# A change to a kernel

A Trainium2 kernel in raw Bass. Each change is traced through the code before it is run; then its result is given, and at the end why.

## The inputs

From the reference program:

~~~python
kernel_name = 'mk_macaron_d1_jaxref_r8_a25a58'
~~~

The reference program's inputs, by name, type and shape:

~~~text
L0_attn_x: float32 [16, 256, 128]
L0_attn_Wq: float32 [128, 128]
L0_attn_Wk: float32 [128, 128]
L0_attn_Wv: float32 [128, 128]
L0_attn_Wo: float32 [128, 128]
L0_ffn_Wr: float32 [128, 8]
L0_ffn_br: float32 [8]
L0_ffn_W1: float32 [8, 128, 512]
L0_ffn_b1: float32 [8, 512]
L0_ffn_W2: float32 [8, 512, 128]
L0_ffn_b2: float32 [8, 128]
~~~

## The kernel

This version passes the check below. Parts that the changes do not touch are left out, as marked.

~~~python
from contextlib import ExitStack
import concourse.bass as bass
from concourse import mybir
ALU = mybir.AluOpType
ACT = mybir.ActivationFunctionType
AX = mybir.AxisListType
F32 = mybir.dt.float32
F16 = mybir.dt.float16
BF16 = mybir.dt.bfloat16
I32 = mybir.dt.int32
P = 128
WSCALE = 64.0
# ... lines 13 to 15 left out
def macaron_kernel(nc, x, Wq, Wk, Wv, Wo, Wr, br, W1, b1, W2, b2, out):
    B, S, D = x.shape
    E, _, H = W1.shape
    NT = B * S // P
    EB = (E - 1).bit_length()
    HC = H // P
    SLOT_T = 2 * P
    SH = SLOT_T // P
    TOPK = 2
    TILES = B * S * TOPK // SLOT_T + E - 1
    REGION = B * S + SLOT_T
    AHEAD = 4
    PAIRS = (TILES - AHEAD) // 2
    HD, NH, WIN = 8, 16, 16
    HP, HG = 4, 4
    QB = 32
    NQ = S // QB
    NT_B = S // P
# ... lines 34 to 39 stand in the diff
    SLOTS = 9
    x_v = x.rearrange("b s d -> (b s) d").rearrange("(n p) d -> p n d", p=P)
    out_v = out.rearrange("b s d -> (b s) d").rearrange("(n p) d -> p n d", p=P)
    with ExitStack() as ctx:
        def sb(name, shape, dt=F32):
            return ctx.enter_context(nc.sbuf_tensor(name, shape, dt))
        def sem(name):
            return ctx.enter_context(nc.semaphore(name))
        xres = sb("xres", [P, NT, D])
# ... lines 49 to 59 left out
        ident = sb("ident", [P, P])
        before = sb("before", [P, P], F16)
        ones16 = sb("ones16", [P, P], F16)
        tie = sb("tie", [P, E])
        region0 = sb("region0", [P, E])
# ... lines 65 to 72 stand in the diff
        guess = sb("guess", [P, NT], I32)
        lg, lg2, eq = (sb(n, [P, W[0], E]) for n in ("lg", "lg2", "eq"))
        one = sb("one", [P, TOPK, NT, E])
# ... lines 76 to 105 stand in the diff
        y = banks[4:6]
        gT = banks[6:8]
        O_N, S0_AT, MT_AT, LG_AT, PX_AT = NT_B * HG * HP * (HD + 1), 288, 320, 352, 384
# ... lines 109 to 135 left out
        past, past_w = (prob[:, k * 16:k * 16 + 16, :].rearrange("p n c -> p (n c)")[:, 0:TILES * E]
# ... lines 137 to 159 left out
        s_const = sem("s_const")
        s_setup = sem("s_setup")
        s_w1h, s_w2h, s_wl = sem("s_w1h"), sem("s_w2h"), sem("s_wl")
        ln_chain, ln_done = sem("ln_chain"), sem("ln_done")
        pT_full, xT_done = sem("pT_full"), sem("xT_done")
        lg_full, route_chain, delta_done, both_done, e2_done = (
            sem(n) for n in ("lg_full", "route_chain", "delta_done", "both_done", "e2_done"))
        px_full, place_chain, slot_done = sem("px_full"), sem("place_chain"), sem("slot_done")
        scattered = [sem(f"scattered{u}") for u in range(2)]
        gsum_chain, gsum_done, gsT_full, gsT_done, b2_full, b2_done, b2s_done = (
            sem(n) for n in ("gsum_chain", "gsum_done", "gsT_full", "gsT_done", "b2_full", "b2_done", "b2s_done"))
        table_chain, table_done, padded = sem("table_chain"), sem("table_done"), sem("padded")
        loaded, stored = [sem(f"loaded{u}") for u in range(2)], [sem(f"stored{u}") for u in range(2)]
        gT_full, gh_done, gl_done = sem("gT_full"), sem("gh_done"), sem("gl_done")
# ... lines 174 to 183 stand in the diff
            sem(n) for n in ("pj_full", "hi_done", "qk_done", "vb_done", "vp_done", "bd_done"))
        sc_full, mx_done, mxd_done, sub_done, exp_done, pt_done = (
            sem(n) for n in ("sc_full", "mx_done", "mxd_done", "sub_done", "exp_done", "pt_done"))
        gs_full, gneg_done, gexp_done, g_chain, p0_done, p0T_full, p0T_done, go_full, gm_done = (
            sem(n) for n in ("gs_full", "gneg_done", "gexp_done", "g_chain", "p0_done", "p0T_full", "p0T_done",
                             "go_full", "gm_done"))
        o_full, mg_chain, dd_done, ee_done, mden_done, mrec_done, att_done = (
            sem(n) for n in ("o_full", "mg_chain", "dd_done", "ee_done", "mden_done", "mrec_done", "att_done"))
        atT_full, atT_done, wo_full, res_done = (sem(n) for n in ("atT_full", "atT_done", "wo_full", "res_done"))
        aTr_done = sem("aTr_done")
        signs_chain, lack_done, ob_done, beside = (
            sem(n) for n in ("signs_chain", "lack_done", "ob_done", "beside"))
        NEWTON = 3
        MG_LINKS = 5
# ... lines 198 to 207 stand in the diff
            link(nc.vector.tensor_tensor(dif[:, :], stats[:, :, 1], stats[:, :, 4], ALU.subtract))
            link(nc.vector.tensor_tensor(var[:, :], stats[:, :, 2], stats[:, :, 5], ALU.add))
# ... lines 210 to 232 left out
        def batches(eng, step):
            def some(i):
                step(i, 1 - i % 2, *(0 <= i + n < B for n in (2, 1, 0, -1, -2)))
            for i in range(-2, 3):
                some(i)
            with eng.Fori(0, (B - 5) // 2) as pair:
                step(3 + pair * 2, 0, True, True, True, True, True)
                step(4 + pair * 2, 1, True, True, True, True, True)
            for i in range(3 + (B - 5) // 2 * 2, B + 2):
                some(i)
        def par(i, odd):
            return i % 2 if isinstance(i, int) else 1 - odd
        def route_beats(beat):
            for k in range(UNITS[0] + 3):
                beat(k, k % 2)
# ... lines 248 to 254 stand in the diff
            with eng.Fori(1, PAIRS) as pair:
                step(pair * 2, 0, AHEAD)
                step(pair * 2 + 1, 1, AHEAD)
            for t in range(2 * PAIRS, TILES):
                step(t, t % 2, min(AHEAD, TILES - 1 - t))
        def pairs_ahead(eng, step):
            with eng.Fori(0, B // 2 - 1) as pair:
                step(pair)
            step(B // 2 - 1)
        def unit_pairs(eng, step):
# ... lines 265 to 271 stand in the diff
        def wait_some(eng, s, value):
            if not (isinstance(value, int) and value <= 0):
                eng.wait_ge(s, value)
        @block.sync
        def _(sp):
            for k in range(4):
                n = NT // 4
                sp.dma_start(xres[:, k * n:(k + 1) * n, :], x_v[:, k * n:(k + 1) * n, :]).then_inc(s_x[k], 16)
            sp.dma_start(wr[:, :], Wr).then_inc(s_r, 16)
            sp.dma_start(br_bc[:, :], br[None, :].broadcast_to([P, E])).then_inc(s_r, 16)
            sp.dma_start(b2s[:, :], b2).then_inc(s_r, 16)
            sp.dma_start(w1f[:, :, :], W1.rearrange("e d h -> d e h")).then_inc(s_w, 16)
            sp.dma_start(w2f[:, :, :, :], W2.rearrange("e (j p) d -> p e j d", p=P)).then_inc(s_w, 16)
            sp.dma_start(b1n[:, :], b1.rearrange("e (j p) -> (e j) p", p=P)).then_inc(s_w, 16)
            for k, w in enumerate((Wq, Wk, Wv, Wo)):
                sp.dma_start(wnat[:, k, :], w).then_inc(s_w, 16)
            def rows(table, n, top):
                return nc.values_load_multi_w_load_instructions(table, engines=(mybir.EngineType.SP,), min_val=0,
                                                                max_val=top)[1]
# ... lines 291 to 299 stand in the diff
                    sp.wait_ge(scattered[u], scattered_by(ffn, UNITS[ffn] + u, u))
                pads = rows(pad_row[0:1, :], E, E * REGION - SLOT_T)
                first = rows(tab_row[0:1, 0:AHEAD], AHEAD, E * REGION - SLOT_T)
                for row in pads:
                    sp.dma_start(xs[bass.ds(row, SLOT_T), :].rearrange("(s p) d -> p s d", p=P), zeros[:, :, :]
                                 ).then_inc(padded, 16)
                sp.wait_ge(padded, 16 * E * (ffn + 1))
# ... lines 307 to 326 stand in the diff
            nc.gpsimd.memset(ident[:, :], 0.0).then_inc(s_setup, 1)
            nc.gpsimd.iota(tie[:, :], [[-1, E]], base=E, channel_multiplier=0,
                           allow_small_or_imprecise_dtypes=True).then_inc(s_const, 1)
            pool.wait_ge(s_setup, 1)
            nc.gpsimd.affine_select(out=ident[:, :], in_=ident[:, :], compare_op=ALU.not_equal, fill=1.0, base=0,
                                    pattern=[[-1, P]], channel_multiplier=1).then_inc(s_const, 1)
            for a, v in ((ones16, 1.0), (before, 1.0), (tri_e, 1.0), (zeros, 0.0)):
                nc.gpsimd.memset(a[:], v).then_inc(s_setup, 1)
            pool.wait_ge(s_setup, 5)
            nc.gpsimd.affine_select(out=before[:, :], in_=before[:, :], compare_op=ALU.is_ge, fill=0.0, base=-1,
# ... lines 337 to 342 stand in the diff
                           allow_small_or_imprecise_dtypes=True).then_inc(s_const, 1)
            nc.gpsimd.iota(tile_no[:, :], [[1, TILES]], base=0, channel_multiplier=0,
                           allow_small_or_imprecise_dtypes=True).then_inc(s_const, 1)
# ... lines 346 to 363 left out
            for j in range(HP):
# ... lines 365 to 367 left out
                for base, step, mult in ((0, 1, -1), (2 * WIN, -1, 1)):
                    settle(nc.gpsimd.affine_select(out=maskb[sj, :, :], in_=maskb[sj, :, :], compare_op=ALU.is_ge,
                                                   fill=NOT_SEEN, base=base, pattern=[[0, NQ], [step, 2 * QB]],
                                                   channel_multiplier=mult))
            for base, step in ((-WIN - 1, 1), (S - 1 + WIN, -1)):
                settle(nc.gpsimd.affine_select(out=maskb[:, :, :], in_=maskb[:, :, :], compare_op=ALU.is_ge,
                                               fill=NOT_SEEN, base=base, pattern=[[step * QB, NQ], [step, 2 * QB]],
                                               channel_multiplier=0))
# ... lines 376 to 382 stand in the diff
                for u in range(2):
                    settle(nc.gpsimd.memset(vbd[sj, u, :, :, j, HD], 1.0))
                settle(nc.gpsimd.tensor_copy(fold[sj, :], ident[sj, sj]))
            nc.gpsimd.memset(row_bit[:, :], 0).then_inc(masks_done, 1)
            def attention_step(i, odd, fetch, project, middle, finish, route):
                if finish:
                    pool.wait_ge(ob_done, i)
                    nc.gpsimd.tensor_tensor(ahead[:, :], o_sb[:, S0_AT:S0_AT + NM], o_sb[:, MT_AT:MT_AT + NM],
                                            ALU.subtract).then_inc(dd_done, 1)
                if project:
                    pool.wait_ge(aT_done, i + 2)
                    if middle:
                        pool.wait_ge(pj_full, SLOTS * (i + 1))
                    nc.gpsimd.tensor_tensor(
                        aTr[:, :, :, :],
                        aT[:, :].rearrange("p (q k) -> p q k", k=QB)[:, :, None, :].broadcast_to([P, NQ + 1, HP, QB]),
                        ones[:, :, None, None].broadcast_to([P, NQ + 1, HP, QB]), ALU.mult).then_inc(aTr_done, 1)
                if finish:
                    merge(i - 1, 1 - par(i, odd))
                if middle:
                    pool.wait_ge(mx_done, i + 1)
                    if finish:
                        pool.wait_ge(o_full, i)
                    nc.gpsimd.tensor_tensor(
                        mxd[:, :, :, :], mx[:, :, :].rearrange("p g q -> p q g")[:, :, :, None].broadcast_to([P, NQ, HG, HP]),
                        strip[:, None, None, :].broadcast_to([P, NQ, HG, HP]), ALU.mult).then_inc(mxd_done, 1)
                if project:
                    u = 1 - par(i, odd)
                    pool.wait_ge(qk_done, 6 * (i + 1) + 6)
                    nc.gpsimd.tensor_tensor(k0[:, u, :, :], krow[:, u, :, WIN:WIN + 1].broadcast_to([P, HG, HP]),
# ... lines 413 to 420 stand in the diff
                k = [b * MG_LINKS]
                def link(ins):
                    ins.then_inc(mg_chain, 1)
                    k[0] = k[0] + 1
# ... lines 425 to 445 left out
                nc.gpsimd.tensor_tensor(att[:, :, :], att[:, :, :], t2[:, :, :], ALU.add).then_inc(att_done, 1)
            def wait_ahead_of_dma(s, value, c, nth):
                pool.wait_ge(carried[c], nth + 1)
                pool.wait_ge(s, value)
# ... lines 450 to 493 stand in the diff
                act.wait_ge(s_w, 16 * N_W)
                nc.scalar.activation(w1h[:, :, :], w1f[:, :, :], ACT.Copy, scale=WSCALE).then_inc(s_w1h, 1)
                nc.scalar.activation(w2h[:, :, :, :], w2f[:, :, :, :], ACT.Copy, scale=WSCALE).then_inc(s_w2h, 1)
            def turn_weights():
                act.wait_ge(b1_full, 1)
                nc.scalar.copy(b1T[:, :], gT[1][:, 0:E * HC]).then_inc(b1_done, 1)
# ... lines 500 to 508 left out
            def attention_step(i, odd, fetch, project, middle, finish, route):
                b = i + 1
                if finish:
                    act.wait_ge(p0T_full, i)
                    nc.scalar.copy(g_pT[:, :, :], gb[:, 256:256 + 2 * NH].rearrange("p (t h) -> p t h", t=2)
                                   ).then_inc(p0T_done, 1)
                if finish:
                    act.wait_ge(o_full, i)
                    nc.scalar.copy(o_sb[:, :], ob[:, 0:MT_AT + NM]).then_inc(ob_done, 1)
                if project:
                    act.wait_ge(aT_full, b + 1)
                    nc.scalar.copy(aT[:, WIN:WIN + S], pj[0][:, 0:S]).then_inc(aT_done, 1)
                if finish:
                    act.wait_ge(dd_done, i)
                    nc.scalar.activation(dd[:, 0, :], ahead[:, :], ACT.Relu)
                    nc.scalar.activation(dd[:, 1, :], ahead[:, :], ACT.Relu, scale=-1.0).then_inc(lack_done, 1)
                    act.wait_ge(lack_done, i)
                    nc.scalar.activation(ee[:, :, :], dd[:, :, :], ACT.Exp, scale=-1.0).then_inc(ee_done, 1)
                if middle:
                    for h in range(2):
                        act.wait_ge(sub_done, 2 * i + h + 1)
                        half = prob[:, 16 * h:16 * h + 16, :]
                        nc.scalar.activation(half, half, ACT.Exp).then_inc(exp_done, 1)
                if project:
                    for k in (1, 2):
                        act.wait_ge(pj_full, SLOTS * b + k)
# ... lines 535 to 540 stand in the diff
                        nc.scalar.copy(hi_k[:, k - 3, :], slots[k][:, 0:PADS]).then_inc(hi_done, 1)
                    values(b, 1 - par(i, odd), finish)
                if middle:
                    act.wait_ge(gneg_done, i + 1)
                    nc.scalar.activation(g_exp[:, :], gb[0:NH, 0:S], ACT.Exp, bias=g_neg[:, 0:1], scale=1.0,
# ... lines 546 to 551 stand in the diff
                for k in range(7, 10):
# ... lines 553 to 566 left out
            def turned_output(i):
                act.wait_ge(atT_full, i)
                nc.scalar.copy(atT[:, 1:S], pj[0][:, 1:S])
                nc.scalar.copy(atT[:, 0:1], pj[0][:, S:S + 1]).then_inc(atT_done, 1)
            def route_x(ffn, m, u, bank):
                act.wait_ge(pT_full, BASE[ffn] + m + 1)
                n = W[ffn] * P
                nc.scalar.copy(xT[:, u, 0:n], bank[:, 0:n]).then_inc(xT_done, 1)
            def route_e(ffn, m, u):
# ... lines 576 to 594 stand in the diff
                for j in range(HC):
                    if j % 2 == 0:
                        act.wait_ge(z_full, 2 * step + j // 2 + 1)
                    if j == 0:
                        wait_some(act, rl0_done, step - 1)
                        wait_some(act, rl1_done, step - 1)
                    ins = nc.scalar.activation(r[:, u, j, :], z[2 * u + j // 2][:, (j % 2) * SLOT_T:(j % 2 + 1) * SLOT_T],
                                               ACT.Relu, bias=b1_t[:, bass.ds(t, 1), j], scale=1.0 / WSCALE)
                    if j % 2:
# ... lines 604 to 621 stand in the diff
                if ffn == 0:
                    batches(act, attention_step)
# ... lines 624 to 628 left out
        def _(dve):
# ... lines 630 to 647 left out
                def link(ins):
                    ins.then_inc(ln_chain, 1)
                    k[0] = k[0] + 1
# ... lines 651 to 656 left out
            def normalise(out, c, at):
                return nc.vector.tensor_scalar(out, xres[:, bass.ds(c, 1), :], mean[:, at:at + 1], rstd[:, at:at + 1],
                                               ALU.subtract, ALU.mult)
# ... lines 660 to 663 left out
            def first_stats():
                for t in range(NT):
                    if t % (NT // 4) == 0:
                        dve.wait_ge(s_x[t // (NT // 4)], 16)
# ... lines 668 to 679 stand in the diff
                    last = batch_stats(m, NT_B)
                if route and project:
# ... lines 682 to 689 left out
                if route:
# ... lines 691 to 697 stand in the diff
                if not (isinstance(i, int) and i == 0):
# ... lines 699 to 712 left out
            def queries_keys(b, u):
                for k in range(1, 7):
# ... lines 715 to 721 left out
                    nc.vector.scalar_tensor_tensor(out=out_rows, in0=high, scalar=neg[:, 0:1], in1=slots[k][:, 0:n],
                                                   op0=ALU.mult, op1=ALU.add).then_inc(qk_done, 1)
            def attention_step(i, odd, fetch, project, middle, finish, route):
# ... lines 725 to 732 stand in the diff
                    softmax_in(i)
                if finish:
                    dve.wait_ge(mden_done, i)
                    nc.vector.reciprocal(mrec[:, :], mden[:, :]).then_inc(mrec_done, 1)
                    dve.wait_ge(go_full, i)
                    nc.vector.tensor_tensor(g_out[:, :], gb[0:NH, 288:288 + D], headrow[:, :], ALU.mult).then_inc(gm_done, 1)
                if middle:
                    if finish:
                        dve.wait_ge(o_full, i)
                    for h in range(2):
                        dve.wait_ge(exp_done, 2 * i + h + 1)
                        nc.vector.transpose(probT[:, 16 * h:16 * h + 16, :, :].rearrange("p n a q -> p (n a q)"),
                                            prob[:, 16 * h:16 * h + 16, :].rearrange("p n c -> p (n c)")).then_inc(pt_done, 1)
                if project:
                    queries_keys(b, 1 - par(i, odd))
                if route:
                    choose(1, i - 2, par(i, odd), ob[:, LG_AT:LG_AT + W[1] * E])
                if middle:
                    dve.wait_ge(gs_full, i + 1)
                    nc.vector.tensor_reduce(g_neg[:, :], gb[0:NH, 0:S], AX.X, ALU.max, negate=True).then_inc(gneg_done, 1)
                if route:
                    assign(1, i - 2, par(i, odd), ob[:, PX_AT:PX_AT + (W[1] + 1) * E])
                if middle:
                    dve.wait_ge(gexp_done, i + 1)
                    nc.vector.reciprocal(g_rec[:, :], g_sum[:, :]).then_inc(g_chain, 1)
                    dve.wait_ge(g_chain, i + 1)
                    if finish:
                        dve.wait_ge(p0T_full, i)
                    nc.vector.tensor_scalar(g_prob[:, :], g_exp[:, :], g_rec[:, 0:1], None, ALU.mult).then_inc(p0_done, 1)
                if finish:
                    dve.wait_ge(wo_full, i)
                    xr = xres[:, bass.ds((i - 1) * NT_B, NT_B), :]
                    nc.vector.tensor_tensor(xr, xr, pj[1][:, 0:S].rearrange("p (t d) -> p t d", t=NT_B),
                                            ALU.add).then_inc(res_done, 1)
# ... lines 767 to 769 left out
                def link(ins):
                    ins.then_inc(route_chain, 1)
                    k[0] = k[0] + 1
                    dve.wait_ge(route_chain, k[0])
# ... lines 774 to 795 left out
            def assign(ffn, m, u, px):
                n, w = BASE[ffn] + m, W[ffn]
                k = [n * PLACE_LINKS]
                def link(ins):
                    ins.then_inc(place_chain, 1)
                    k[0] = k[0] + 1
                def settle():
                    dve.wait_ge(place_chain, k[0])
                at = bass.ds(m * w, w)
# ... lines 805 to 825 left out
            def gate_sums(ffn, m):
                n, w = BASE[ffn] + m, W[ffn]
                at = bass.ds(m * w, w)
# ... lines 829 to 837 left out
            def add_b2(ffn, m):
                n, w = BASE[ffn] + m, W[ffn]
                dve.wait_ge(b2_full, n + 1)
                xr = xres[:, bass.ds(m * w, w), :]
# ... lines 842 to 854 left out
            def tile_table(ffn):
                k = [ffn * TABLE_LINKS]
                def link(ins):
                    ins.then_inc(table_chain, 1)
                    k[0] = k[0] + 1
                    dve.wait_ge(table_chain, k[0])
                V = nc.vector
# ... lines 862 to 874 left out
                link(V.tensor_scalar(t_ok[:, :], past[:, :, E - 1], -1.0, 1.0, ALU.mult, ALU.add))
                link(V.tensor_tensor(t_sum[:, :], tile_no[:, :], t_sum[:, :], ALU.subtract))
# ... lines 877 to 883 stand in the diff
                    link(V.scalar_tensor_tensor(out=t_pack[:, 0:TILES - k_], in0=t_e[:, k_:TILES],
                                                scalar=float(1 << EB * k_), in1=t_pack[:, 0:TILES - k_],
                                                op0=ALU.mult, op1=ALU.add))
                V.tensor_copy(tab_e[:, :], t_pack[0:1, :])
                V.tensor_copy(pad_row[:, :], taken[0:1, :]).then_inc(table_done, 1)
# ... lines 889 to 895 left out
                V.tensor_reduce(b1_t[:, :, :], b1_w[:, :, :, :], AX.X, ALU.add).then_inc(b1t_done, 1)
                if ffn == 0:
# ... lines 898 to 916 stand in the diff
                nc.vector.tensor_tensor(gl[:, u, :], gT[u][:, 0:SLOT_T], gh[:, u, :], ALU.subtract).then_inc(gl_done, 1)
            def split_r(step, u):
# ... lines 919 to 957 stand in the diff
                            batch_stats(other, NT_B).then_inc(beside, 1)
                        dve.wait_ge(add_chain, n + 1)
                last.then_inc(added, 1)
                dve.wait_ge(added, n + 1)
            first_stats()
            for k in range(2):
# ... lines 964 to 970 stand in the diff
            route_beats(route_beat)
# ... lines 972 to 979 left out
            def add_pair(pair):
                for u in range(2):
# ... lines 982 to 984 left out
                        gate_sums(1, m + 1)
# ... lines 986 to 996 stand in the diff
            def turn_weights():
                pe.wait_ge(s_w, 16 * N_W)
                pe.wait_ge(b2_done, UNITS[0])
                nc.tensor.transpose(gT[1][:, 0:E * HC], b1n[:, :], ident[0:E * HC, 0:E * HC]).then_inc(b1_full, 1)
# ... lines 1001 to 1017 left out
            def attention_step(i, odd, fetch, project, middle, finish, route):
# ... lines 1019 to 1096 left out
            def weigh(b, u):
# ... lines 1098 to 1104 left out
                for t in range(NT_B):
                    for g in range(HG):
                        at = S0_AT + t * NH + g * HP
# ... lines 1108 to 1117 left out
                for q in range(NQ):
                    for g in range(HG):
                        j, t = q % (P // QB), q // (P // QB)
                        at = (t * HG + g) * HP * (HD + 1)
# ... lines 1122 to 1157 left out
                                                    wvT[:, :], start=True, stop=True)
                    last.then_inc(pj_full, 1)
# ... lines 1160 to 1166 stand in the diff
                for t in range(W[ffn]):
                    last = nc.tensor.matmul(logits[:, t * E:(t + 1) * E], xT[:, u, t * P:(t + 1) * P], wr[:, :],
                                            start=True, stop=True)
                last.then_inc(lg_full, 1)
            def route_p(ffn, m, u, px):
                w = W[ffn]
                pe.wait_ge(delta_done, BASE[ffn] + m + 1)
                wait_some(pe, slot_done, BASE[ffn] + m)
# ... lines 1175 to 1205 left out
            def g_transposes(t, u):
                step = now[0] * TILES + t
# ... lines 1208 to 1214 stand in the diff
                pe.wait_ge(gl_done, step + 1)
                for j in range(HC):
# ... lines 1217 to 1245 left out
            def tile_step(t, u, left):
# ... lines 1247 to 1249 left out
                    g_transposes(t + 2, u)
                if left >= 1:
# ... lines 1252 to 1258 stand in the diff
            for ffn in range(2):
                now[0] = ffn
# ... lines 1261 to 1297 left out
~~~

## The check

Each version is built for the chip and then run in the instruction-level simulator with its race detector on. The run must end, and the outputs must be finite and agree with the reference within bounds. A version can fail by a data race, a semaphore race, a deadlock, NaN or inf, wrong values, a read of memory that it has not written, or a refusal by the build. The simulator fills memory that was never written with NaN and refuses most reads of bytes that still belong to an earlier tile. The race detector takes semaphore waits and drains, with what follows from them, as order. Queue order serves between TensorE's matmuls and transposes, except in the row-tile case below; on another engine it does not order a compute instruction's write after an earlier compute instruction's read, whatever the distance. It also counts as data races, when nothing orders them, two engines on one PSUM bank and 32-partition quadrant, reads included; two matmuls from different row tiles of one tiling mode into one bank and quadrant; and two Pool instructions in which different Q7 cores both read or both write the same 16 partitions, the cores being counted from each operand's start partition. A wait on an engine's compute instruction covers its earlier compute instructions. Most reads of SBUF or PSUM bytes last written under another tensor's name are refused, padding included.

## Change 1, to the kernel above

~~~diff
--- before.py
+++ after.py
@@ -34,6 +34,8 @@
     W = (2 * NT_B, NT_B)
     UNITS = (NT // W[0], NT // W[1])
     BASE = (0, UNITS[0])
+    RING = 4
+    DW = D + 2
     UT = NT_B
     NM = NT_B * NH
     PADS = S + 2 * WIN
@@ -65,8 +67,8 @@
         exp_no = sb("exp_no", [P, E])
         tri_e = sb("tri_e", [P, E, E])
         tile_no = sb("tile_no", [P, TILES])
-        zeros = sb("zeros", [P, SH, D])
-        xn = sb("xn", [P, NT, D])
+        zeros = sb("zeros", [P, SH, DW])
+        xn = sb("xn", [P, RING * W[0], TOPK, DW])
         xT = sb("xT", [P, 2, W[0] * P])
         stats = sb("stats", [P, NT, 6])
         mean, dif, rstd, var, half, newton = (sb(n, [P, NT]) for n in ("mean", "dif", "rstd", "var", "half", "newton"))
@@ -76,30 +78,32 @@
         both = sb("both", [P, 2, W[0], E], F16)
         m1, m2, pick, den = (sb(n, [P, W[0]]) for n in ("m1", "m2", "pick", "den"))
         edelta, e2 = sb("edelta", [P, 2, W[0]]), sb("e2", [P, 2, W[0]])
-        gate = sb("gate", [P, TOPK, NT])
+        tag = sb("tag", [P, TOPK, NT, 2])
+        gate = tag[:, :, :, 1]
         place = sb("place", [P, W[0], E])
         taken = sb("taken", [P, E])
         slot = sb("slot", [P, TOPK, NT])
         slot_i = sb("slot_i", [P, 2, TOPK, W[0]], I32)
-        cnt, cnt_f, cum, cum_ex, shift = (sb(n, [P, E]) for n in ("cnt", "cnt_f", "cum", "cum_ex", "shift"))
+        cnt, cnt_f, cum = (sb(n, [P, E]) for n in ("cnt", "cnt_f", "cum"))
         cnt_i = sb("cnt_i", [P, E], I32)
         tri_w = sb("tri_w", [P, E, E])
         b1_t = sb("b1_t", [P, TILES, HC])
         t_e, t_sum, t_ok, t_pack = (sb(n, [P, TILES]) for n in ("t_e", "t_sum", "t_ok", "t_pack"))
         tab_e, tab_row = sb("tab_e", [1, TILES], I32), sb("tab_row", [1, TILES], I32)
         pad_row = sb("pad_row", [1, E], I32)
-        pickw = sb("pickw", [P, NT, E])
-        ysl = sb("ysl", [P, TOPK, NT])
         carrier = sb("carrier", [P, 2])
-        yix = sb("yix", [P, 2, TOPK, UT], I32)
-        xg = sb("xg", [P, 2, SH, D])
+        xg = sb("xg", [P, 2, SH, DW])
+        meta = sb("meta", [P, TILES, SH, 2])
+        y_row = sb("y_row", [P, 2, SH], I32)
+        idle = sb("idle", [P, 1])
         gh, gl = sb("gh", [P, 2, SLOT_T], F16), sb("gl", [P, 2, SLOT_T], F16)
         r = sb("r", [P, 2, HC, SLOT_T])
         rh, rl = sb("rh", [P, 2, HC, SLOT_T], F16), sb("rl", [P, 2, HC, SLOT_T], F16)
         ysb = sb("ysb", [P, 2, SH, D])
         yg = sb("yg", [P, 2, TOPK, UT, D])
-        xs = nc.dram_tensor("dispatch_rows", [E * REGION, D], F32).ap()
-        ys = nc.dram_tensor("expert_rows", [TILES * SLOT_T, D], F32).ap()
+        xs = nc.dram_tensor("dispatch_rows", [E * REGION, DW], F32).ap()
+        ys = nc.dram_tensor("result_rows", [TOPK * B * S + SLOT_T, D], F32).ap()
+        ys_v = ys[0:TOPK * B * S, :].rearrange("(k n p) d -> p k n d", k=TOPK, p=P)
         psum = ctx.enter_context(nc.psum_tensor("psum", [P, 8, 512], F32))
         banks = [psum[:, i, :] for i in range(8)]
         z = banks[0:4]
@@ -174,10 +178,10 @@
         z_full, r_done, rh_done, rl0_done, rl1_done = (
             sem(n) for n in ("z_full", "r_done", "rh_done", "rl0_done", "rl1_done"))
         y_full, y_done = sem("y_full"), sem("y_done")
-        yix_done, gathered, add_chain, added = (
-            sem("yix_done"), [sem(f"gathered{u}") for u in range(2)], sem("add_chain"), sem("added"))
+        fetched, add_chain, added = [sem(f"fetched{u}") for u in range(2)], sem("add_chain"), sem("added")
+        tagged = sem("tagged")
         s_out = sem("s_out")
-        carried = [sem("carried_scatter"), sem("carried_gather")]
+        carried = [sem("carried_scatter"), sem("carried_result")]
         c_pool, c_dve, wT_full, wT_done, masks_done = (sem(n) for n in ("c_pool", "c_dve", "wT_full", "wT_done", "masks_done"))
         aln_chain, aln_done, aT_full, aT_done = (sem(n) for n in ("aln_chain", "aln_done", "aT_full", "aT_done"))
         pj_full, hi_done, qk_done, vb_done, vp_done, bd_done = (
@@ -198,10 +202,10 @@
         LN_LINKS = 1 + 7 + 3 + 3 * NEWTON
         ROUTE_LINKS = 12
         PLACE_LINKS = 9
-        TABLE_LINKS = 24
+        TABLE_LINKS = 23
         N_W = 7
         b1t_chain, b1t_done = sem("b1t_chain"), sem("b1t_done")
-        ysl_chain, ysl_last = sem("ysl_chain"), sem("ysl_last")
+        taken_reset = sem("taken_reset")
         b1_full, b1_done = sem("b1_full"), sem("b1_done")
         def moments(stats, mean, dif, var, link, settle):
             link(nc.vector.tensor_tensor(mean[:, :], stats[:, :, 1], stats[:, :, 4], ALU.add))
@@ -248,7 +252,7 @@
         def there(k):
             return 0 <= k < UNITS[0]
         def place_of(ffn, m, u, t):
-            return m * W[0] + t if ffn == 0 else u * W[1] + t
+            return m % RING * W[0] + t if ffn == 0 else u * W[1] + t
         def tiles(eng, step):
             for t in range(2):
                 step(t, t, AHEAD)
@@ -265,7 +269,6 @@
             step(0)
             with eng.Fori(1, B // 2) as pair:
                 step(pair)
-        UNIT_DMAS = 16 * TOPK * UT
         def scattered_by(ffn, m, u):
             before_ = sum(16 * TOPK * W[f] * UNITS[f] // 2 for f in range(ffn))
             return before_ + 8 * TOPK * W[ffn] * (m - u)
@@ -291,9 +294,13 @@
             def load(row, u):
                 sp.dma_start(xg[:, u, :, :], xs[bass.ds(row, SLOT_T), :].rearrange("(s p) d -> p s d", p=P)
                              ).then_inc(loaded[u], 16)
-            def store(t, u):
-                sp.dma_start(ys[bass.ds(t * SLOT_T, SLOT_T), :].rearrange("(s p) d -> p s d", p=P),
-                             ysb[:, u, :, :]).then_inc(stored[u], 16)
+            def fetch(ffn, m, u):
+                wait_some(sp, added, ffn * B + m - 1)
+                for k in range(TOPK):
+                    sp.dma_start(yg[:, u, k, :, :], ys_v[:, k, bass.ds(m * UT, UT), :]).then_inc(fetched[u], 16)
+            def attention_step(i, odd, fetch_next, project, middle, finish, route):
+                if fetch_next:
+                    fetch(0, i + 2, par(i, odd))
             for ffn in range(2):
                 sp.wait_ge(table_done, ffn + 1)
                 for u in range(2):
@@ -307,20 +314,27 @@
                 for t in range(2):
                     load(first[t], t)
                 for t in range(2):
-                    sp.wait_ge(gT_full, ffn * TILES + t + 1)
+                    sp.wait_ge(gh_done, ffn * TILES + t + 1)
                     load(first[2 + t], t)
                 def step(t, u, left):
                     if left >= AHEAD:
                         row, = rows(tab_row[0:1, bass.ds(t + AHEAD, 1)], 1, E * REGION - SLOT_T)
-                        sp.wait_ge(gT_full, ffn * TILES + t + 3)
+                        sp.wait_ge(gh_done, ffn * TILES + t + 3)
                         load(row, u)
-                    sp.wait_ge(y_done, ffn * TILES + t + 1)
-                    store(t, u)
                 tiles(sp, step)
-            for k in range(4):
+                for u in range(2):
+                    sp.wait_ge(stored[u], 32 * (ffn + 1) * ((TILES + 1 - u) // 2))
+                if ffn == 0:
+                    batches(sp, attention_step)
+            def store_out(k):
+                n = NT // 4
                 sp.wait_ge(added, B + B // 4 * (k + 1))
-                n = NT // 4
                 sp.dma_start(out_v[:, k * n:(k + 1) * n, :], xres[:, k * n:(k + 1) * n, :]).then_inc(s_out, 16)
+            for m in range(B):
+                fetch(1, m, m % 2)
+                if m >= B // 4 and m % (B // 4) == 1:
+                    store_out(m // (B // 4) - 1)
+            store_out(3)
             sp.wait_ge(s_out, 16 * 4)
         @block.gpsimd
         def _(pool):
@@ -337,6 +351,10 @@
                                     pattern=[[1, P]], channel_multiplier=-1).then_inc(s_const, 1)
             nc.gpsimd.affine_select(out=tri_e[:, :, :], in_=tri_e[:, :, :], compare_op=ALU.is_ge, fill=0.0, base=0,
                                     pattern=[[1, E], [-1, E]], channel_multiplier=0).then_inc(s_const, 1)
+            nc.gpsimd.iota(zeros[:, :, D], [[P, SH]], base=TOPK * B * S, channel_multiplier=1,
+                           allow_small_or_imprecise_dtypes=True).then_inc(s_const, 1)
+            nc.gpsimd.iota(tag[:, :, :, 0], [[B * S, TOPK], [P, NT]], base=0, channel_multiplier=1,
+                           allow_small_or_imprecise_dtypes=True).then_inc(s_const, 1)
             nc.gpsimd.iota(region0[:, :], [[REGION, E]], base=0, channel_multiplier=0,
                            allow_small_or_imprecise_dtypes=True).then_inc(s_const, 1)
             nc.gpsimd.iota(exp_no[:, :], [[1, E]], base=0, channel_multiplier=0,
@@ -376,7 +394,7 @@
             for base, step, mult in ((0, 1, -HD), (HD - 1, -1, HD)):
                 settle(nc.gpsimd.affine_select(out=headrow[:, :], in_=headrow[:, :], compare_op=ALU.is_ge, fill=0.0,
                                                base=base, pattern=[[step, D]], channel_multiplier=mult))
-            pool.wait_ge(s_const, 7)
+            pool.wait_ge(s_const, 9)
             settle(nc.gpsimd.tensor_copy(identb[:, :], ident[:, :]))
             for j in range(HP):
                 sj = slice(QB * j, QB * (j + 1))
@@ -413,8 +431,6 @@
                                             strip[:, None, :].broadcast_to([P, HG, HP]), ALU.mult).then_inc(bd_done, 1)
                     nc.gpsimd.tensor_tensor(q0[:, u, :, :], qrow[:, u, :, 0:1].broadcast_to([P, HG, NH]),
                                             strip16[:, :, :], ALU.mult).then_inc(bd_done, 1)
-                if fetch:
-                    gather(0, i + 2, par(i, odd))
                 if route:
                     scatter(1, i - 2, par(i, odd))
             def merge(b, u):
@@ -450,44 +466,30 @@
                 nc.gpsimd.tensor_tensor(carrier[:, c:c + 1], ones[:, :], ones[:, :], ALU.mult).then_inc(carried[c], 1)
             def scatter(ffn, m, u):
                 n = BASE[ffn] + m
-                wait_ahead_of_dma(slot_done, n + 1, 0, n)
+                wait_ahead_of_dma(tagged, n + 1, 0, n)
                 for t in range(W[ffn]):
                     for k in range(TOPK):
                         pool.indirect_dma_start(
                             xs, bass.IndirectOffsetOnAxis(ap=slot_i[:, u, k, t:t + 1], axis=0),
-                            xn[:, place_of(ffn, m, u, t), :], None).then_inc(scattered[u], 16)
+                            xn[:, place_of(ffn, m, u, t), k, :], None).then_inc(scattered[u], 16)
             def scatter_beat(k, u):
                 if there(k - 2):
                     scatter(0, k - 2, u)
-            def gather(ffn, m, u):
-                wait_some(pool, added, ffn * B + m - 1)
-                wait_ahead_of_dma(yix_done, ffn * B + m + 1, 1, ffn * B + m)
-                for t in range(UT):
-                    for k in range(TOPK):
-                        pool.indirect_dma_start(yg[:, u, k, t, :], None, ys,
-                                                bass.IndirectOffsetOnAxis(ap=yix[:, u, k, t:t + 1], axis=0)
-                                                ).then_inc(gathered[u], 16)
-            def low_r(step, u):
-                pool.wait_ge(rh_done, 2 * step + 1)
-                nc.gpsimd.tensor_tensor(rl[:, u, 0:2, :], r[:, u, 0:2, :], rh[:, u, 0:2, :], ALU.subtract
-                                        ).then_inc(rl0_done, 1)
+            def scatter_results(t, u):
+                step = now[0] * TILES + t
+                wait_ahead_of_dma(y_done, step + 1, 1, step)
+                for h in range(SH):
+                    pool.indirect_dma_start(ys, bass.IndirectOffsetOnAxis(ap=y_row[:, u, h:h + 1], axis=0),
+                                            ysb[:, u, h, :], None).then_inc(stored[u], 16)
             def tile_step(t, u, left):
-                if left >= 1:
-                    low_r(now[0] * TILES + t + 1, 1 - u)
+                scatter_results(t, u)
             now = [0]
             route_beats(scatter_beat)
             for ffn in range(2):
                 now[0] = ffn
-                low_r(ffn * TILES, 0)
                 tiles(pool, tile_step)
-                for u in range(2):
-                    pool.wait_ge(stored[u], 16 * (ffn + 1) * ((TILES + 1 - u) // 2))
                 if ffn == 0:
                     batches(pool, attention_step)
-            def gather_pair(pair):
-                for u in range(2):
-                    gather(1, pair * 2 + u, u)
-            unit_pairs(pool, gather_pair)
         @block.scalar
         def _(act):
             def prepare_weights():
@@ -535,6 +537,7 @@
                         nc.scalar.copy(hi_q[:, k - 1, :], slots[k]).then_inc(hi_done, 1)
                 if route:
                     route_x(1, i - 2, par(i, odd), banks[3])
+                    twin(1, i - 2, par(i, odd))
                 if project:
                     for k in range(3, 7):
                         act.wait_ge(pj_full, SLOTS * b + k)
@@ -546,6 +549,7 @@
                                          accum_out=g_sum[:, 0:1]).then_inc(gexp_done, 1)
                 if route:
                     route_e(1, i - 2, par(i, odd))
+                    tag_rows(1, i - 2, par(i, odd))
                 if finish and not project:
                     turned_output(i)
             def values(b, u, finish):
@@ -576,19 +580,34 @@
                 n = W[ffn]
                 act.wait_ge(delta_done, BASE[ffn] + m + 1)
                 nc.scalar.activation(e2[:, u, 0:n], edelta[:, u, 0:n], ACT.Exp).then_inc(e2_done, 1)
+            def twin(ffn, m, u):
+                act.wait_ge(ln_done, BASE[ffn] + m + 1)
+                a = place_of(ffn, m, u, 0)
+                nc.scalar.copy(xn[:, a:a + W[ffn], 1, 0:D], xn[:, a:a + W[ffn], 0, 0:D])
+            def tag_rows(ffn, m, u):
+                n = BASE[ffn] + m
+                act.wait_ge(place_chain, (n + 1) * PLACE_LINKS)
+                a = place_of(ffn, m, u, 0)
+                nc.scalar.copy(xn[:, a:a + W[ffn], :, D:DW],
+                               tag[:, :, bass.ds(m * W[ffn], W[ffn]), :].rearrange("p k t c -> p t k c")
+                               ).then_inc(tagged, 1)
             def b2_copy(ffn, m):
                 act.wait_ge(gsT_full, BASE[ffn] + m + 1)
                 n = W[ffn] * P
                 nc.scalar.copy(gsT[:, 0:n], banks[6][0:E, 0:n]).then_inc(gsT_done, 1)
             def route_beat(k, u):
+                if there(k - 2):
+                    tag_rows(0, k - 2, u)
                 if there(k):
                     route_x(0, k, u, banks[u])
+                    twin(0, k, u)
                 if there(k - 2):
                     b2_copy(0, k - 2)
                 if there(k - 1):
                     route_e(0, k - 1, 1 - u)
-            def high_g(step, u):
-                act.wait_ge(gT_full, step + 1)
+            def high_g(t, u):
+                act.wait_ge(gT_full, now[0] * TILES + t + 1)
+                nc.scalar.copy(meta[:, bass.ds(t, 1), :, :], xg[:, u:u + 1, :, D:DW])
                 nc.scalar.copy(gh[:, u, :], gT[u][:, 0:SLOT_T]).then_inc(gh_done, 1)
             def relu(t, u):
                 step = now[0] * TILES + t
@@ -604,18 +623,19 @@
                         ins.then_inc(r_done, 1)
             def tile_step(t, u, left):
                 if left >= 2:
-                    high_g(now[0] * TILES + t + 2, u)
+                    high_g(t + 2, u)
                 if left >= 1:
                     relu(t + 1, 1 - u)
             now = [0]
+            act.wait_ge(s_const, 9)
             route_beats(route_beat)
             turn_weights()
             prepare_weights()
             for ffn in range(2):
                 now[0] = ffn
                 act.wait_ge(table_done, ffn + 1)
-                high_g(ffn * TILES, 0)
-                high_g(ffn * TILES + 1, 1)
+                high_g(0, 0)
+                high_g(1, 1)
                 act.wait_ge(b1t_done, ffn + 1)
                 relu(0, 0)
                 tiles(act, tile_step)
@@ -668,12 +688,16 @@
                     last = nc.vector.bn_stats(stats[:, t, :], xres[:, t, :])
                 stats_to_scale(slice(0, NT), 0, last)
             def first_norm(k):
+                if k >= RING:
+                    dve.wait_ge(scattered[k % 2], scattered_by(0, k - RING + 2, k % 2))
                 for t in range(k * W[0], (k + 1) * W[0]):
-                    last = normalise(xn[:, t:t + 1, :], t, t)
+                    at = place_of(0, k, 0, t - k * W[0])
+                    last = normalise(xn[:, at:at + 1, 0, 0:D], t, t)
                 last.then_inc(ln_done, 1)
             def norms(i, u, project, route):
                 b, m = i + 1, i - 2
                 if project:
+                    nc.vector.tensor_scalar(idle[:, :], mean[:, 0:1], 0.0, None, ALU.mult)
                     last = batch_stats(b, 0)
                 else:
                     dve.wait_ge(res_done, m + 1)
@@ -691,7 +715,7 @@
                     dve.wait_ge(scattered[u], scattered_by(1, m, u))
                     for t in range(NT_B):
                         at = place_of(1, m, u, t)
-                        last = normalise(xn[:, at:at + 1, :], m * NT_B + t, NT_B + t)
+                        last = normalise(xn[:, at:at + 1, 0, 0:D], m * NT_B + t, NT_B + t)
                     last.then_inc(ln_done, 1)
             def softmax_in(i):
                 dve.wait_ge(sc_full, i + 1)
@@ -725,8 +749,6 @@
                 b = i + 1
                 if project:
                     add_rows(0, b, 1 - par(i, odd), i - 2 if route else None)
-                if fetch:
-                    row_numbers(0, i + 2, par(i, odd))
                 if project or route:
                     norms(i, par(i, odd), project, route)
                 if middle:
@@ -877,7 +899,9 @@
                 link(V.tensor_scalar(t_sum[:, :], t_sum[:, :], float(SLOT_T), None, ALU.mult))
                 link(V.scalar_tensor_tensor(out=t_sum[:, :], in0=t_e[:, :], scalar=float(REGION), in1=t_sum[:, :],
                                             op0=ALU.mult, op1=ALU.add))
-                link(V.tensor_tensor(tab_row[:, :], t_sum[0:1, :], t_ok[0:1, :], ALU.mult))
+                link(V.tensor_tensor(t_sum[:, :], t_sum[:, :], t_ok[:, :], ALU.mult))
+                link(V.scalar_tensor_tensor(out=tab_row[:, :], in0=past[0:1, :, E - 1], scalar=taken[0:1, 0:1],
+                                            in1=t_sum[0:1, :], op0=ALU.mult, op1=ALU.add))
                 link(V.tensor_tensor(t_e[:, :], t_e[:, :], t_ok[:, :], ALU.mult))
                 link(V.tensor_copy(t_pack[:, :], t_e[:, :]))
                 for k_ in range(1, 3):
@@ -898,19 +922,8 @@
                     prepare_weights()
                 low_g(ffn * TILES, 0)
                 low_g(ffn * TILES + 1, 1)
-                link(V.tensor_tensor(cum_ex[:, :], cum[:, :], cnt[:, :], ALU.subtract))
-                link(V.scalar_tensor_tensor(out=shift[:, :], in0=cum_ex[:, :], scalar=float(SLOT_T), in1=region0[:, :],
-                                            op0=ALU.mult, op1=ALU.subtract))
-                for h in range(TOPK):
-                    V.tensor_tensor(pickw[:, :, :], one[:, h, :, :], shift[:, None, :].broadcast_to([P, NT, E]),
-                                    ALU.mult).then_inc(ysl_chain, 1)
-                    dve.wait_ge(ysl_chain, ffn * 6 + 3 * h + 1)
-                    V.tensor_reduce(ysl[:, h, :], pickw[:, :, :], AX.X, ALU.add).then_inc(ysl_chain, 1)
-                    dve.wait_ge(ysl_chain, ffn * 6 + 3 * h + 2)
-                    V.tensor_tensor(ysl[:, h, :], ysl[:, h, :], slot[:, h, :], ALU.add).then_inc(ysl_chain, 1)
-                V.tensor_copy(taken[:, :], region0[:, :]).then_inc(ysl_last, 1)
-                dve.wait_ge(ysl_last, ffn + 1)
-                dve.wait_ge(ysl_chain, ffn * 6 + 6)
+                V.tensor_copy(taken[:, :], region0[:, :]).then_inc(taken_reset, 1)
+                dve.wait_ge(taken_reset, ffn + 1)
                 assert k[0] == (ffn + 1) * TABLE_LINKS
             def low_g(step, u):
                 dve.wait_ge(gh_done, step + 1)
@@ -919,39 +932,35 @@
                 for h in range(2):
                     dve.wait_ge(r_done, 2 * step + h + 1)
                     nc.vector.tensor_copy(rh[:, u, 2 * h:2 * h + 2, :], r[:, u, 2 * h:2 * h + 2, :]).then_inc(rh_done, 1)
-                dve.wait_ge(rh_done, 2 * step + 2)
-                nc.vector.tensor_tensor(rl[:, u, 2:4, :], r[:, u, 2:4, :], rh[:, u, 2:4, :], ALU.subtract
-                                        ).then_inc(rl1_done, 1)
+                for h, done in enumerate((rl0_done, rl1_done)):
+                    dve.wait_ge(rh_done, 2 * step + h + 1)
+                    nc.vector.tensor_tensor(rl[:, u, 2 * h:2 * h + 2, :], r[:, u, 2 * h:2 * h + 2, :],
+                                            rh[:, u, 2 * h:2 * h + 2, :], ALU.subtract).then_inc(done, 1)
             def result(t, u):
                 step = now[0] * TILES + t
                 dve.wait_ge(y_full, step + 1)
                 wait_some(dve, stored[u], stored_before(t, u))
-                nc.vector.tensor_copy(ysb[:, u, :, :], y[u][:, 0:SLOT_T].rearrange("p (s d) -> p s d", s=SH)
-                                      ).then_inc(y_done, 1)
+                nc.vector.tensor_scalar(y_row[:, u:u + 1, :], meta[:, bass.ds(t, 1), :, 0], 0.0, None, ALU.add)
+                for h in range(SH):
+                    last = nc.vector.tensor_scalar(ysb[:, u, h, :], y[u][:, h * D:(h + 1) * D],
+                                                   meta[:, bass.ds(t, 1), h, 1], None, ALU.mult)
+                last.then_inc(y_done, 1)
             def stored_before(t, u):
-                return 16 * (now[0] * ((TILES + 1 - u) // 2)) + (t - u) * 8
+                return 32 * (now[0] * ((TILES + 1 - u) // 2)) + (t - u) * 16
             def tile_step(t, u, left):
                 if left >= 2:
                     low_g(now[0] * TILES + t + 2, u)
                 if left >= 1:
                     split_r(now[0] * TILES + t + 1, 1 - u)
                 result(t, u)
-            def row_numbers(ffn, m, u):
-                wait_some(dve, gathered[u], UNIT_DMAS // 2 * (ffn * B + m - u))
-                nc.vector.tensor_scalar(yix[:, u, :, :], ysl[:, :, bass.ds(m * UT, UT)], 0.0, None, ALU.add
-                                        ).then_inc(yix_done, 1)
             def add_rows(ffn, m, u, other=None):
                 n = ffn * B + m
                 if other is not None:
                     dve.wait_ge(res_done, other + 1)
-                dve.wait_ge(gathered[u], UNIT_DMAS // 2 * (n - u) + UNIT_DMAS)
+                dve.wait_ge(fetched[u], 8 * TOPK * (n - u) + 16 * TOPK)
+                xr = xres[:, bass.ds(m * UT, UT), :]
                 for h in range(TOPK):
-                    for t in range(UT):
-                        c = m * UT + t
-                        xr = xres[:, bass.ds(c, 1), :]
-                        last = nc.vector.scalar_tensor_tensor(out=xr, in0=yg[:, u, h, t, :],
-                                                              scalar=gate[:, h, bass.ds(c, 1)], in1=xr,
-                                                              op0=ALU.mult, op1=ALU.add)
+                    last = nc.vector.tensor_tensor(xr, xr, yg[:, u, h, :, :], ALU.add)
                     if h == 0:
                         last.then_inc(add_chain, 1)
                         if other is not None:
@@ -964,7 +973,7 @@
                 first_norm(k)
             dve.wait_ge(s_r, 16 * 3)
             nc.vector.tensor_scalar(b2s[:, :], b2s[:, :], WSCALE, None, ALU.mult).then_inc(c_dve, 1)
-            dve.wait_ge(s_const, 7)
+            dve.wait_ge(s_const, 9)
             nc.vector.tensor_copy(taken[:, :], region0[:, :]).then_inc(c_dve, 1)
             dve.wait_ge(c_dve, 2)
             now = [0]
@@ -986,11 +995,7 @@
                     add_b2(1, m)
                     dve.wait_ge(b2_done, BASE[1] + m + 1)
                     add_rows(1, m, u)
-                    if not isinstance(pair, int):
-                        row_numbers(1, m + 2, u)
             gate_sums(1, 0)
-            row_numbers(1, 0, 0)
-            row_numbers(1, 1, 1)
             pairs_ahead(dve, add_pair)
         @block.tensor
         def _(pe):
@@ -1160,7 +1165,7 @@
             def route_t(ffn, m, u, bank):
                 pe.wait_ge(ln_done, BASE[ffn] + m + 1)
                 for t in range(W[ffn]):
-                    last = nc.tensor.transpose(bank[:, t * P:(t + 1) * P], xn[:, place_of(ffn, m, u, t), :], ident[:, :])
+                    last = nc.tensor.transpose(bank[:, t * P:(t + 1) * P], xn[:, place_of(ffn, m, u, t), 0, 0:D], ident[:, :])
                 last.then_inc(pT_full, 1)
             def route_l(ffn, m, u, logits):
                 pe.wait_ge(xT_done, BASE[ffn] + m + 1)
@@ -1208,7 +1213,7 @@
                 pe.wait_ge(loaded[u], 16 * (now[0] * ((TILES + 1 - u) // 2) + 1) + (t - u) * 8)
                 wait_some(pe, gl_done, step - 1)
                 for h in range(SH):
-                    last = nc.tensor.transpose(gT[u][:, h * P:(h + 1) * P], xg[:, u, h, :], ident[:, :])
+                    last = nc.tensor.transpose(gT[u][:, h * P:(h + 1) * P], xg[:, u, h, 0:D], ident[:, :])
                 last.then_inc(gT_full, 1)
             def up(t, u, e):
                 step = now[0] * TILES + t
@@ -1252,7 +1257,7 @@
                     up(t + 1, 1 - u, e_of[0][u + 1])
                 down(t, u, e_of[0][u])
             now = [0]
-            pe.wait_ge(s_const, 7)
+            pe.wait_ge(s_const, 9)
             pe.wait_ge(s_r, 16 * 3)
             route_beats(route_beat)
             turn_weights()
~~~

### Trace

**Step 1. The diff by hunk.**
- Constants: RING = 4, DW = D + 2.
- `zeros` and `xg` rows widen to DW. `xn` becomes a ring `[RING*W[0], TOPK, DW]`.
- `gate` becomes column 1 of the new `tag`. `meta`, `y_row` and `idle` are new. `pickw`, `ysl`, `yix`, `cum_ex`, `shift` go.
- `xs` rows are DW wide. `ys` is indexed by (k, token) plus SLOT_T spare rows.
- Semaphores: `fetched`, `tagged`, `taken_reset` come. `gathered`, `yix_done`, `ysl_*` go. TABLE_LINKS is 23.
- SP: `fetch` replaces the Pool gathers, the store moves off SP, loads wait on `gh_done`, output stores interleave.
- Pool: two iotas, `scatter` waits on `tagged`, `scatter_results` is new, `low_r` and `gather` go.
- Scalar: `twin`, `tag_rows` and the `meta` copy.
- Vector: ring wait, `idle`, table rows, both `rl` halves, gated result, simpler `add_rows`.
- TensorE: slices to `0:D`; `s_const` is 9.

**Step 2. Shapes and constants.** `O_N = NT_B*HG*HP*(HD+1)` lies below `S0_AT` = 288 and equals it for NT_B = 2, so S = 256, W = (4, 2). `xn` takes 16*2*130*4 = 16640 bytes per partition, replacing NT*512 (if D = 128). `pickw` goes too. Growth is small or negative. `s_const` had 7 increments and two iotas make 9; all four printed waits now say 9.

**Step 3. Pads.** `zeros` is memset, Pool waits `s_setup` 5, then the iota writes column D with ids 2BS + 128s + p. SP reads `zeros` after `table_done`, and Vector reaches that past `s_const` 9. Column D+1 stays 0, so a pad row has gate 0 and a spare target. Ids reach 2BS+255, inside `ys`.

**Step 4. Is an empty tile still harmless?** Formerly it loaded row 0, which now would carry a real token id. The new `tab_row` is `past*taken[0] + t_sum*t_ok`: an empty tile gets `taken[0,0]`, the start of expert 0's 256 pad rows. All 256 are written before `wait_ge(padded, ...)`. `taken` is reset only later in `tile_table`. Links: 24 + 1 - 2 = 23. Correct.

**Step 5. Ring reuse.** For k = 4, `scattered_by(0, 2, 0)` = 16*4*2 = 128: unit 0 issues 8 DMAs of 16, all landed. For k = 5 the call is `scattered_by(0, 3, 1)`, also 128. The scatter waited `tagged`, which follows `twin` and `route_x`, which waited `pT_full`; so Scalar and TensorE reads are also behind it. Does the wait hang? `first_norm(k+2)` in beat k would need `assign(k-2)` first if both are in that beat. The order inside Vector's beat is left out, so nothing can be charged.

**Step 6. `twin` and `tag_rows`.** `twin` waits `ln_done`, before which Vector waited for old scatters. `tag_rows` waits `place_chain` (n+1)*9. The tag view and its destination are both [P, W, 2, 2]. The later increment `tagged` covers `twin`. Is `slot_i` covered, now that `scatter` drops `slot_done`? That needs the ninth link to follow the `slot_i` write; `assign`'s body is left out. Vector's `link` there takes any number of earlier instructions with it, but the lines do not show the order. It remains open.

**Step 7. Attention tail.** Scalar now waits for `assign` inside `tag_rows(1, ...)`, after `route_e` has given `e2_done`. Vector's `assign` precedes its waits on `gexp_done` and `wo_full`. It needs `px_full`; TensorE's order is left out. No printed cycle.

**Step 8. Tiles.** `load` of t+4 waits `gh_done` t+3. Scalar's `meta` copy from `xg` precedes that `gh` copy and follows `gT_full`, so both readers are done. `meta` shapes [P,1,SH,2] match. Vector's `result` reads `meta` after `low_g` waited `gh_done`. Before y_row/ysb slot 0 is reused at t = 2, `stored_before` = 32: two DMAs of tile 0. At the end SP waits 32*(ffn+1)*count. `y_done` is on the last of the instructions, covering `y_row`. The copy from PSUM has one PSUM tensor and an SBUF pointer scalar, which is legal.

**Step 9. Removed `low_r`.** Vector now waits `rh_done` 2*step+1 and +2 and raises `rl0_done`, `rl1_done` once each per step. `rl` reuse: `split_r(t+1)` follows `result(t-1)`, which waited `y_full` of tile t-1, the last user of that slot. Scalar's waits on step-1 keep their meaning.

**Step 10. Do result scatters overlap?** Real ids k*BS + 128n + p are unique. Two halves of one tile have distinct pad ids. Pads of tiles t and t+1, however, may name the same spare rows, and those two scatters are unordered; only t+2 waits for t. No instruction reads the spare rows, as `ys_v` ends at TOPK*B*S, so values are safe. Whether the detector resolves indirect destinations row by row is not shown; the passing kernel keeps many unordered scatters into `xs` in flight, so a whole-tensor reading is excluded. This is the largest exposure to B.

**Step 11. Fetches.** m = 0 and 1 need no `added`; m = 2 waits 1, the add of m = 0, freeing `yg[0]`. `fetched` thresholds are 32 at n = 0 or 1 and 64 at n = 2 or 3, full totals of the two DMAs per unit. Row layout matches `tag`. SP reads `ys` only past both `stored` waits. FFN 1's writes of `ys` follow `y_done`, behind all Vector waits on `fetched`.

**Step 12. Add, `idle` and output.** The h = 1 add waits `add_chain`. `idle` reads `mean` settled by earlier chains, and the stats chain's wait on a later Vector instruction covers it before `mean` is rewritten; `idle` is never read. `store_out` runs for k = 0, 1, 2 when B//4 > 1, then 3. The Fori over (B-5)//2 points to such a B. `gate` writes in the second routing meet no late reader, since `add_rows` no longer uses it.

**Step 13. Weighing.** No printed line shows a certain failure. The riskiest new access is the spare-row write of neighbouring tiles, which no wait orders, though nothing reads those rows. For ordinary rows it closes on unique `tag` ids and on `sp.wait_ge(stored[u], 32 * ...)`. Next come the unseen order of `slot_i` against the ninth `place_chain` link and the ring wait's place in Vector's beat. The forecast is a pass, with a data race as the main alternative.

Verdict before the run: it passes the check (chance of passing: 64 in 100).

### Result

The version failed with a data race.

~~~text
RaceCondition: Single-core race (core 0)
WRITE(result_rows) without proper synchronization with prior op WRITE(result_rows) that updates stored0 to 592, but this WRITE only waited on stored0 >= 576. Both are SDMA packets (numbered per (queue, engine) ring, over the whole run, in the order their producers registered them): prior is packet #136 on SWDGE queue 0 (qPoolDynamic) engine 7; current is packet #138 on SWDGE queue 0 (qPoolDynamic) engine 0: different SDMA engines of one queue, and nothing but a waited semaphore orders packets across engines. Remedy: wait the earlier DMA's semaphore before issuing the later one, or keep every p [cut]
Prior Instruction I-1151 :  PL DMACopy out=[dt.float32@result_rows_set:[[128, 8448], [1, 128]]] in=[dt.float32@ysb_set:[[512, 128], [1, 128]], dt.int32@y_row_set:[[4, 128], [1, 1]], R[Pool_last_index_1149]] queue=qPoolDynamic mode=Copy oob_is_err=True cce_op=AluOpType.bypass single_packet=False ant_dge_precooked=False  update:S[stored0]+=16
Current Instruction I-1160 :  PL DMACopy out=[dt.float32@result_rows_set:[[128, 8448], [1, 128]]] in=[dt.float32@ysb_set+256:[[512, 128], [1, 128]], dt.int32@y_row_set+2:[[4, 128], [1, 1]], R[Pool_last_index_1158]] queue=qPoolDynamic mode=Copy oob_is_err=True cce_op=AluOpType.bypass single_packet=False ant_dge_precooked=False  update:S[stored1]+=16
~~~

## Trying a fix

Step 10 found it. I-1151 (`y_row` slot 0, raising stored0 to 592) and I-1160 (slot 1, raising stored1) scatter neighbouring tiles' first halves; stored0 >= 576 covers only earlier tiles of slot 0. Pool must await the neighbour's full count. The message is cut.

~~~diff
--- before.py
+++ after.py
@@ -478,4 +478,5 @@
             def scatter_results(t, u):
                 step = now[0] * TILES + t
+                wait_some(pool, stored[1 - u], 32 * (now[0] * ((TILES + u) // 2)) + (t + u) * 16)
                 wait_ahead_of_dma(y_done, step + 1, 1, step)
                 for h in range(SH):
~~~

Before tile t, slot 1 - u has received 16 * (t + u) in this pass, so the new wait covers both halves of tile t - 1, and slot 0's start in the second pass too. Vector's wait already covers t - 2. Pool awaits only scatters it has issued, so no cycle arises, and later increments follow the wait. The attention phase and second pass may still hide a fault, chiefly around unseen lines, but a pass is likelier. Chance of passing: 77 in 100.

The patched version passed the check.

The run confirms that waiting for the neighbouring tile's full count removes the reported race; the patched version was not run on a chip. It cures the fault with more order than needed: every result scatter now waits for the tile before it, though real rows are unique. The overlap of neighbouring tiles' scatters is given up. Separate spare rows for the two slots would be another cure, which was not run: `ys` would need SLOT_T more rows, and the line that writes `y_row` would have to shift the spare ids alone, since it now treats real and spare ids alike.

## Why change 1 failed

The check counts two unordered writes to the same DRAM bytes as a data race, read or not. Before the change `store(t, u)` gave each tile its own rows, at `t * SLOT_T`.

The Trainium skill's DMA page makes the completion semaphore the only order between such DMAs, so the order of the two writes is open on a chip too. There `ys_v` never reads spare rows, and gate 0 writes zeros for finite inputs, so this race could not have changed the outputs.

The trace in hindsight. Step 10 found the right pair and named it the largest exposure, but set against it that "No instruction reads the spare rows". That argument settles values, not the race rule, which needs no reader.

The same step inferred that the detector does not treat the whole tensor as one access. If rows are resolved, equal row ids are precisely what it reports, so the inference argued for the failure.

Step 4 closed with "Correct" after showing that every empty tile loads the same 256 rows; it never carried those ids into `scatter_results`. `TILES = B * S * TOPK // SLOT_T + E - 1` reserves for the worst split, so a milder split leaves empty tiles at the end. The message prints no row ids.

Step 13's "No printed line shows a certain failure" sought certainty where a probable race was enough to change the forecast. The recounts of 128, 32 and 64 in steps 5, 8 and 11 hold, and the patched version passes with those lines unchanged.

To carry over. When padding in a scatter is sent to dummy rows, check whether two DMAs in flight can name the same dummy row; that the row is never read protects the values but does not satisfy a check on unordered writes.
